# A change to a kernel

A Trainium2 kernel in raw Bass. Each change is traced through the code before it is run; then its result is given, and at the end why.

## The inputs

The reference program's inputs, by name, type and shape:

~~~text
L0_attn_x: float32 [16, 256, 128]
L0_attn_w_qkv: float32 [128, 384]
L0_attn_w_out: float32 [128, 128]
L0_attn_b_out: float32 [128]
L0_attn_proj: float32 [16, 8, 32]
L0_ffn_router_w: float32 [8, 128]
L0_ffn_router_b: float32 [8]
L0_ffn_temperature: float32 [1]
L0_ffn_wg: float32 [8, 128, 256]
L0_ffn_wp: float32 [8, 128, 256]
L0_ffn_wo: float32 [8, 256, 128]
~~~

## The kernel

This version passes the check below. Parts that the changes do not touch are left out, as marked.

~~~python
from contextlib import ExitStack
import concourse.bass as bass
from concourse import mybir
F32 = mybir.dt.float32
F32R = mybir.dt.float32r
I32 = mybir.dt.int32
ALU = mybir.AluOpType
ACT = mybir.ActivationFunctionType
AX_X = mybir.AxisListType.X
P = 128
LN_EPS = 1e-5
DEN_EPS = 1e-6
# ... lines 13 to 16 left out
def build_program(nc, x, wqT, wkT, wv, w_out, b_out, proj, router_wT, router_b, temperature, w_expert, out):
    D = wv.shape[0]
    NT = x.shape[1] // D
    NB = NT // 2
    HEADS, F = 16, proj.shape[1]
    HD = D // HEADS
    E = router_wT.shape[1]
# ... lines 24 to 26 left out
    CH = FEAT // P
    HC = HEADS // CH
    VC = HC * HD
    AUG = VC + HC
    TOPK = 2
    ST = 256
    SLOT_TILES = (NT * P * TOPK - E) // ST + E
    LOOP = 6
    GROUP = 4
    NG = NT // GROUP
    BY_ACT = 2
    LOOP_FROM = 2
    LINKS = 8
# ... lines 40 to 45 stand in the diff
    SPARE = SLOT_TILES * ST
    TOKENS = NT * P
    slots_x = nc.dram_tensor("slots_x", [SLOT_TILES * ST, DX], F32, kind="Internal").ap()
    rows_y = nc.dram_tensor("rows_y", [SLOT_TILES * ST + TOPK * TOKENS, D], F32, kind="Internal").ap()
    with ExitStack() as ctx:
        def sb(name, shape, dt=F32):
            return ctx.enter_context(nc.sbuf_tensor(name, shape, dt))
        def sem(name):
            return ctx.enter_context(nc.semaphore(name))
        ident = sb("ident", [P, P])
        ones = sb("ones", [P, P])
        earlier = sb("earlier", [P, P])
        head_of_row = sb("head_of_row", [P, HEADS])
        chunk_mask = sb("chunk_mask", [P, AUG])
        rank_of_expert = sb("rank_of_expert", [P, E])
        tile_number = sb("tile_number", [P, SLOT_TILES, E])
        scan_keep = sb("scan_keep", [P, E, NT])
        spare_row = sb("spare_row", [P, 2 * SLOT_TILES])
        eps_tile = sb("eps_tile", [P, 1])
        zeros = sb("zeros", [P, 2 * DX])
        acc = sb("acc", [P, NT, D])
        xn = sb("xn", [P, NT, DX])
        xnT = sb("xnT", [P, NT * P])
        wqT_sb, wkT_sb, wv_sb, w_out_sb = (sb(n, [P, D]) for n in ("wqT_sb", "wkT_sb", "wv_sb", "w_out_sb"))
        b_out_sb = sb("b_out_sb", [P, D])
# ... lines 71 to 78 left out
        stats = sb("stats", [P, NT, 6])
        moments = sb("moments", [P, NT, 2])
        std = sb("std", [P, NT])
        rstd = sb("rstd", [P, NT])
        shift = sb("shift", [P, NT])
# ... lines 84 to 94 left out
        W = NT * E
        scores = sb("scores", [P, W])
        row_max, row_sum, row_ln = (sb(n, [P, NT]) for n in ("row_max", "row_sum", "row_ln"))
# ... lines 98 to 101 left out
        gate_sum, gate_inv, best_rank = (sb(n, [P, NT]) for n in ("gate_sum", "gate_inv", "best_rank"))
        top = [sb(f"top{k}", [P, NT]) for k in range(TOPK)]
        chosen = [sb(f"chosen{k}", [P, W]) for k in range(TOPK)]
        is_best, ranked, mask = (sb(n, [P, W]) for n in ("is_best", "ranked", "mask"))
        top_sum, top_inv = sb("top_sum", [P, NT]), sb("top_inv", [P, NT])
        second_weight = sb("second_weight", [P, NT])
        totals, prefix, start = (sb(n, [P, E, NT]) for n in ("totals", "prefix", "start"))
        position, picked = sb("position", [P, W]), [sb(f"picked{k}", [P, W]) for k in range(TOPK)]
        padded_i, tiles_i = sb("padded_i", [P, E], I32), sb("tiles_i", [P, E], I32)
        tiles_f, tiles_end, first_slot = (sb(n, [P, E]) for n in ("tiles_f", "tiles_end", "first_slot"))
        slot_f = [sb(f"slot_f{k}", [P, NT]) for k in range(TOPK)]
        slot_i = [sb(f"slot_i{k}", [P, NT], I32) for k in range(TOPK)]
        past = sb("past", [P, SLOT_TILES, E])
        expert_f = sb("expert_f", [P, SLOT_TILES])
        expert_i = sb("expert_i", [P, SLOT_TILES], I32)
        w_tile = [sb(f"w_tile{i}", [P, 3 * FF]) for i in range(LOOP)]
        x_tile = [sb(f"x_tile{i}", [P, 2, USED]) for i in range(LOOP)]
        w_high = [sb(f"w_high{i}", [P, 2 * FF], F32R) for i in range(2)]
        w_low = [sb(f"w_low{i}", [P, 2 * FF], F32R) for i in range(2)]
        xT_high = [sb(f"xT_high{i}", [P, ST], F32R) for i in range(2)]
# ... lines 122 to 129 stand in the diff
        ND = CH * AUG
        x_landed = [sem(f"x_landed{g}") for g in range(NG)]
        feature_weights_landed, weights_landed, zeros_landed = (
            sem(n) for n in ("feature_weights_landed", "weights_landed", "zeros_landed"))
        zeros_set, consts_set, ident_set, chunk_mask_set = (
            sem(n) for n in ("zeros_set", "consts_set", "ident_set", "chunk_mask_set"))
        stats_done, moments_done, std_done, rstd_done, shift_done = (
            sem(n) for n in ("stats_done", "moments_done", "std_done", "rstd_done", "shift_done"))
        xn_by_dve, xn_by_act = sem("xn_by_dve"), sem("xn_by_act")
        xnT_ready, xnT_copied, scores_ready, base_added = (
            sem(n) for n in ("xnT_ready", "xnT_copied", "scores_ready", "base_added"))
        diag_ready, w_feat_ready, w_feat_copied = sem("diag_ready"), sem("w_feat_ready"), sem("w_feat_copied")
        xT_staged = [sem(f"xT_staged{i}") for i in range(2)]
        z_ready, z_negmax, z_shifted, feat_ready = (
            sem(n) for n in ("z_ready", "z_negmax", "z_shifted", "feat_ready"))
        v_ready, v_copied, kv_ready, kv_masked = (sem(n) for n in ("v_ready", "v_copied", "kv_ready", "kv_masked"))
        qT_ready, qT_copied, nd_ready, den_step, att_ready = (
            sem(n) for n in ("qT_ready", "qT_copied", "nd_ready", "den_step", "att_ready"))
        attT_ready, attT_copied, proj_ready, acc_added = (
            sem(n) for n in ("attT_ready", "attT_copied", "proj_ready", "acc_added"))
        route_step = sem("route_step")
        row_shifted, row_exped, row_summed, row_lned, row_normed = (
            sem(n) for n in ("row_shifted", "row_exped", "row_summed", "row_lned", "row_normed"))
        cols_in, col_maxed, col_summed, col_lned, col_normed, rows_in = (
            sem(n) for n in ("cols_in", "col_maxed", "col_summed", "col_lned", "col_normed", "rows_in"))
        gates_exped, mask_ready, counts_ready, slots_ready, experts_ready = (
            sem(n) for n in ("gates_exped", "mask_ready", "counts_ready", "slots_ready", "experts_ready"))
# ... lines 157 to 164 stand in the diff
            sem(n) for n in ("xT_ready", "up_ready", "relu_done", "hidden_ready", "y_ready", "y_copied"))
        planes_landed = [sem(f"planes_landed{i}") for i in range(PLANES)]
        planes_added, group_added = sem("planes_added"), sem("group_added")
        out_stored = sem("out_stored")
        N_FEATURE_WEIGHTS, N_WEIGHTS = 4, 5
        def routing_tile(j):
            return (j % 2) * NB + j // 2
        def by_tile(t):
            return t[:, :].rearrange("p (i e) -> p i e", e=E)
        def wide(t, n):
            return t[:, :].unsqueeze(2).broadcast_to([P, t.shape[1], n])
        def over_tiles(t, n):
            return t[:, :].unsqueeze(1).broadcast_to([P, n, t.shape[1]])
        def qT_bank(h, route):
            return QT_BANK if h == 0 or route else ROUTE_BANK
        def late(v, n):
            return not isinstance(v, int) or v >= n
        def attend_early(engine, step):
            step(-1, -1, 1, back=False, tail=False, route=True)
            step(0, 0, 0, tail=False, route=True)
            for b in range(1, LOOP_FROM):
                step(b, b // 2, b % 2)
            with engine.Fori(LOOP_FROM // 2, EARLY // 2) as i:
                step(2 * i, i, 0)
                step(2 * i + 1, i, 1)
        def attend_late(step):
            for b in range(EARLY, NB + 1):
# ... lines 192 to 197 stand in the diff
            return t[:, :].rearrange("p (two n) -> p two n", two=2)
        def exists(k):
            return not isinstance(k, int) or k < SLOT_TILES
        def experts(engine, step):
            for k in range(LOOP):
                step(k // LOOP, k % LOOP)
            last = (SLOT_TILES - LOOP + 1) // LOOP
            with engine.Fori(1, last) as q:
                for r in range(LOOP):
                    step(q, r)
            for k in range(LOOP * last, SLOT_TILES):
                step(k // LOOP, k % LOOP)
        block = ctx.enter_context(nc.Block())
        @block.sync
        def _(sp):
            for g in range(NG):
                cols = slice(g * GROUP * D, (g + 1) * GROUP * D)
                sp.dma_start(acc[:, g * GROUP:(g + 1) * GROUP, :].rearrange("p j d -> p (j d)"),
                             x[:, cols]).then_inc(x_landed[g], 16)
            for dst, src in ((wv_sb[:, :], wv), (w_out_sb[:, :], w_out), (b_out_sb[:, :], b_out.broadcast_to([P, D])),
                             (router_b_sb[:, :], router_b.broadcast_to([P, E])),
                             (temp_sb[:, :], temperature.broadcast_to([P, 1]))):
                sp.dma_start(dst, src).then_inc(weights_landed, 16)
            sp.wait_ge(zeros_set, 1)
            ZR = ST * SLOT_TILES // P
            for r in range(0, ZR, 2):
                rows = slots_x.rearrange("(p r) d -> p (r d)", p=P)
                sp.dma_start(rows[:, r * DX:(r + 2) * DX], zeros[:, :]).then_inc(zeros_landed, 16)
            def stage(f_half, par):
                f = 2 * f_half + par
                sp.wait_ge(z_ready, 4 * (f - 1))
                sp.wait_ge(v_ready, f - 1)
                cols = bass.ds(f * (2 * P), 2 * P)
                sp.dma_start(xT_stage[par][:, :], xnT[:, cols]).then_inc(xT_staged[par], 16)
            sp.wait_ge(xnT_copied, NG)
            with sp.Fori(LOOP_FROM // 2, EARLY // 2) as i:
                stage(i, 1)
                stage(i + 1, 0)
            expert_reg = sp.alloc_register("expert_reg")
# ... lines 237 to 243 stand in the diff
            def load_weights(k, q, r):
                sp.reg_load(expert_reg, expert_i[0:1, bass.ds(k, 1)])
                e = bass.ds(sp.snap(expert_reg, min_val=0, max_val=E - 1), 1)
                if late(k, LOOP):
                    sp.wait_ge(y_ready, k - LOOP + 1)
                sp.dma_start(w_tile[r][:, :], w_expert[e, :, :].rearrange("a p n -> (a p) n"))\
                    .then_inc(w_landed[r], 16)
            def expert_step(q, r):
                weights, rows = ahead(LOOP - 1, q, r), ahead(4, q, r)
                if exists(weights[0]) and late(weights[0], LOOP):
                    load_weights(*weights)
                if exists(rows[0]):
                    load_rows(*rows)
            sp.wait_ge(experts_ready, 1)
            for k in range(LOOP):
                load_weights(*ahead(k, 0, 0))
            for i in range(2):
                sp.wait_ge(scattered[i], 16 * NT * TOPK // 2)
# ... lines 262 to 269 stand in the diff
                    sp.wait_ge(group_added, g - PLANES + 1)
                cols = slice(g * GROUP * D, (g + 1) * GROUP * D)
                for k in range(TOPK):
                    sp.dma_start(y_plane[k][g % PLANES][:, :], planes[k, :, cols]).then_inc(planes_landed[g % PLANES], 16)
            def store_group(g):
                sp.wait_ge(group_added, g + 1)
                sp.wait_ge(acc_added, GROUP // 2 * (g + 1))
                cols = slice(g * GROUP * D, (g + 1) * GROUP * D)
                sp.dma_start(out[:, cols], acc[:, g * GROUP:(g + 1) * GROUP, :].rearrange("p j d -> p (j d)"))\
                    .then_inc(out_stored, 16)
            for g in range(PLANES):
                load_planes(g)
            for g in range(NG):
                if g + PLANES < NG:
                    load_planes(g + PLANES)
                store_group(g)
            sp.wait_ge(out_stored, 16 * NG)
        @block.gpsimd
        def _(pool):
            def row_after(k):
                pool.iota(xn[:, :, D], pattern=[[1, NT]], base=SPARE + k * TOKENS, channel_multiplier=NT,
                          allow_small_or_imprecise_dtypes=True).then_inc(meta_set, 1)
            pool.memset(zeros[:, :], 0.0).then_inc(zeros_set, 1)
            pool.memset(xn[:, :, D:DX], 0.0).then_inc(zeros_set, 1)
# ... lines 294 to 303 left out
                               pattern=[[-1, P]], channel_multiplier=1).then_inc(ident_set, 1)
            pool.affine_select(out=head_of_row[:, :], in_=head_of_row[:, :], compare_op=ALU.is_ge, fill=0.0, base=0,
                               pattern=[[-HD, HEADS]], channel_multiplier=1).then_inc(zeros_set, 1)
            pool.affine_select(out=earlier[:, :], in_=earlier[:, :], compare_op=ALU.is_ge, fill=0.0, base=-1,
                               pattern=[[1, P]], channel_multiplier=-1).then_inc(consts_set, 1)
            pool.wait_ge(zeros_set, 7)
            pool.affine_select(out=head_of_row[:, :], in_=head_of_row[:, :], compare_op=ALU.is_ge, fill=0.0,
                               base=HD - 1, pattern=[[HD, HEADS]], channel_multiplier=-1).then_inc(ident_set, 1)
            row_after(0)
            pool.iota(spare_row[:, :], pattern=[[P, 2 * SLOT_TILES]], base=0, channel_multiplier=1,
                      allow_small_or_imprecise_dtypes=True).then_inc(consts_set, 1)
            pool.memset(scan_keep[:, :, 0:1], 0.0).then_inc(consts_set, 1)
            pool.iota(rank_of_expert[:, :], pattern=[[-1, E]], base=E, channel_multiplier=0,
# ... lines 317 to 331 stand in the diff
                pool.wait_ge(slots_ready, k + 1)
                if k == 1:
                    for i in range(2):
                        pool.wait_ge(scattered[i], 16 * NT // 2)
                    row_after(1)
                    pool.tensor_copy(in_token_order(xn, D + 1), in_routing_order(second_weight)).then_inc(meta_set, 1)
                    pool.wait_ge(meta_set, 3)
                for j in range(NT):
                    i = routing_tile(j)
# ... lines 341 to 356 stand in the diff
                                   y_plane[1][g % PLANES][:, :], ALU.add).then_inc(planes_added, 1)
        CONSTS = 9
        @block.tensor
        def _(pe):
            def feature_weights():
                pe.wait_ge(diag_ready, 1)
                diag = proj_diag[:, :, :].rearrange("p h f -> p (h f)")
                pe.matmul(bank[2][:, :], wkT_sb[:, :], diag, start=True, stop=True).then_inc(w_feat_ready, 1)
                pe.matmul(bank[3][:, :], wqT_sb[:, :], diag, start=True, stop=True).then_inc(w_feat_ready, 1)
            def keep_warm(n, free_bank):
                for _ in range(n):
                    pe.matmul(bank[free_bank][:, 0:P], ones[:, :], ones[:, :], start=True, stop=True)
            def transposes(g):
                if g >= 2:
                    pe.wait_ge(xnT_copied, g - 1)
                pe.wait_ge(xn_by_dve, g + 1)
                pe.wait_ge(xn_by_act, g + 1)
                for t in range(GROUP):
                    mm = pe.transpose(bank[g % 2][:, t * P:(t + 1) * P], xn[:, g * GROUP + t, 0:D], ident[:, :])
                mm.then_inc(xnT_ready, 1)
            def router(g):
                pe.wait_ge(xnT_copied, g + 1)
                for t in range(GROUP):
                    j = g * GROUP + t
# ... lines 381 to 388 left out
            for g in range(NG):
# ... lines 390 to 399 left out
            def z(n, f, f_half, par):
                if n == 0 and not isinstance(f, int):
                    pe.wait_ge(xT_staged[par], 16 * (f_half + par - LOOP_FROM // 2))
                if late(f, 1):
                    pe.wait_ge(z_shifted, 4 * f + n - 3)
                pe.matmul(bank[Z_BANK + n][:, :], xT(f, par, n % 2), w_feat[:, n // 2, :],
                          start=True, stop=True).then_inc(z_ready, 1)
            def v(f, par):
                if late(f, 1):
# ... lines 409 to 413 left out
            def kv(b, par):
                pe.wait_ge(feat_ready, 4 * b + 2)
                pe.wait_ge(v_copied, b + 1)
                if late(b, 1):
                    pe.wait_ge(att_ready, b)
                if isinstance(b, int) and b == EARLY:
                    pe.wait_ge(y_copied, SLOT_TILES)
# ... lines 421 to 425 left out
            def qT(h, b, par, route):
# ... lines 427 to 432 left out
                elif late(b, 2):
# ... lines 434 to 461 left out
            def route_link(n):
                part = n % 5
                if n < 0:
                    router(NG - 1)
# ... lines 466 to 483 left out
            def step(b, b_half, par, front=True, back=True, tail=True, route=False):
                f, f_half, f_par = b + 1, b_half + par, 1 - par
                link = LINKS * f if route else None
                if front:
                    z(0, f, f_half, f_par)
                elif back:
                    keep_warm(6, ROUTE_BANK)
                if route:
                    route_link(link - 1)
                if front:
                    z(1, f, f_half, f_par)
                if route:
                    for n in range(3):
                        route_link(link + n)
                    z(2, f, f_half, f_par)
                    route_link(link + 3)
                    route_link(link + 4)
                    z(3, f, f_half, f_par)
                    route_link(link + 5)
                    route_link(link + 6)
                if front:
                    v(f, f_par)
                if back:
                    kv(b, par)
                if tail:
                    attention_T(b - 1)
                if not front and back:
                    keep_warm(3, ROUTE_BANK)
                if back:
                    qT(0, b, par, route)
                if front and not route:
                    z(2, f, f_half, f_par)
                if back:
                    qT(1, b, par, route)
                if route and back:
                    route_link(link + LINKS)
                if front and not route:
                    z(3, f, f_half, f_par)
                if tail:
                    project(b - 1, last=not back, route=route)
                if not front and back:
                    keep_warm(3, Z_BANK)
                if back:
                    numden(b, par)
            pe.wait_ge(xnT_copied, NG)
            pe.wait_ge(w_feat_copied, 2)
            attend_early(pe, step)
            def rows_T(k, q, r):
                pe.wait_ge(rows_landed[r], 16 * (q + 1))
                if late(k, 2):
                    pe.wait_ge(xT_low_ready, k - 1)
                for t in range(2):
                    mm = pe.transpose(bank[r % 2][:, t * P:(t + 1) * P], x_tile[r][:, t, 0:D], ident[:, :])
                mm.then_inc(xT_ready, 1)
            def up(k, q, r):
# ... lines 539 to 541 left out
                if late(k, 2):
# ... lines 543 to 551 left out
            def down(k, q, r):
                pe.wait_ge(hidden_ready, k + 1)
                if late(k, 2):
                    pe.wait_ge(y_copied, k - 1)
                for t in range(2):
                    for c in range(FC):
                        at = 2 * FF + c * D
                        mm = pe.matmul(bank[6 + r % 2][:, t * D:(t + 1) * D], hidden[r % 2][:, c, t * P:(t + 1) * P],
                                       w_tile[r][:, at:at + D], start=(c == 0), stop=(c == FC - 1))
                mm.then_inc(y_ready, 1)
            def expert_step(q, r):
                if exists(ahead(2, q, r)[0]):
                    rows_T(*ahead(2, q, r))
                if exists(ahead(1, q, r)[0]):
                    up(*ahead(1, q, r))
                down(*ahead(0, q, r))
            pe.wait_ge(v_copied, EARLY + 1)
            pe.wait_ge(z_shifted, 4 * (EARLY + 1))
            pe.wait_ge(acc_added, EARLY - 1)
            pe.wait_ge(att_ready, EARLY)
# ... lines 572 to 574 left out
            experts(pe, expert_step)
            attend_late(step)
        @block.scalar
        def _(act):
# ... lines 579 to 583 left out
            def root(g):
                act.wait_ge(moments_done, g + 1)
                tiles = slice(g * GROUP, (g + 1) * GROUP)
                act.activation(std[:, tiles], moments[:, tiles, 1], ACT.Sqrt, bias=eps_tile[:, :])\
                    .then_inc(std_done, 1)
            def normalise(g):
                act.wait_ge(shift_done, g + 1)
                for j in range((g + 1) * GROUP - BY_ACT, (g + 1) * GROUP):
                    ins = act.activation(xn[:, j, 0:D], acc[:, j, :], ACT.Identity, bias=shift[:, j:j + 1],
                                         scale=rstd[:, j:j + 1])
                ins.then_inc(xn_by_act, 1)
            def copy_xnT(g):
                act.wait_ge(xnT_ready, g + 1)
                act.copy(xnT[:, g * GROUP * P:(g + 1) * GROUP * P], bank[g % 2][:, :]).then_inc(xnT_copied, 1)
            for g in range(NG + 2):
                if g < NG:
                    root(g)
                if 1 <= g <= NG:
# ... lines 602 to 609 left out
            def features(n, f, par):
                act.wait_ge(z_shifted, 4 * f + n + 1)
                if late(f, 2):
# ... lines 613 to 617 left out
            def copy_v(f, par):
                act.wait_ge(v_ready, f + 1)
                if late(f, 2):
# ... lines 621 to 623 left out
            def copy_qT(h, b, route):
                act.wait_ge(qT_ready, 2 * b + h + 1)
                if late(b, 1):
                    act.wait_ge(nd_ready, b)
                act.copy(qT_sb[h][:, :], bank[qT_bank(h, route)][:, :]).then_inc(qT_copied, 1)
            def copy_attT(b):
                act.wait_ge(attT_ready, b + 1)
                if late(b, 1):
# ... lines 632 to 651 left out
            def step(b, b_half, par, front=True, back=True, tail=True, route=False):
                f, f_par = b + 1, 1 - par
                link = LINKS * f if route else None
                def links(*slots):
                    for n in slots:
                        if route:
                            route_link(link + n)
                links(0)
                if front:
                    features(0, f, f_par)
                links(1, 2)
                if front:
                    features(1, f, f_par)
                links(3, 4)
                if route:
                    features(2, f, f_par)
                    links(5, 6, 7)
                if back:
                    copy_qT(0, b, route)
                if tail:
                    copy_attT(b - 1)
                if route:
                    copy_v(f, f_par)
                if back:
                    copy_qT(1, b, route)
                if front and not route:
                    copy_v(f, f_par)
                    features(2, f, f_par)
                if front:
                    features(3, f, f_par)
            attend_early(act, step)
            def rows_high(k, q, r):
                act.wait_ge(xT_ready, k + 1)
                if late(k, 2):
# ... lines 686 to 690 left out
            def relu(k, q, r):
                act.wait_ge(up_ready, 2 * k + 1)
                if late(k, 2):
                    act.wait_ge(hidden_ready, k - 1)
                act.activation(gate_act[r % 2][:, :], bank[2 + r % 2][:, :], ACT.Relu).then_inc(relu_done, 1)
            def expert_step(q, r):
                if exists(ahead(2, q, r)[0]):
                    rows_high(*ahead(2, q, r))
                    weights_high(*ahead(2, q, r))
                if exists(ahead(1, q, r)[0]):
                    relu(*ahead(1, q, r))
# ... lines 702 to 706 left out
            experts(act, expert_step)
            attend_late(step)
        @block.vector
        def _(dve):
# ... lines 711 to 716 left out
            def statistics(g):
                dve.wait_ge(x_landed[g], 16)
                for t in range(GROUP):
                    ins = dve.bn_stats(stats[:, g * GROUP + t, :], acc[:, g * GROUP + t, :])
                ins.then_inc(stats_done, 1)
                dve.wait_ge(stats_done, g + 1)
                for t in range(GROUP):
                    ins = dve.bn_aggr(moments[:, g * GROUP + t, :], stats[:, g * GROUP + t, :])
                ins.then_inc(moments_done, 1)
            def normalise(g):
                tiles = slice(g * GROUP, (g + 1) * GROUP)
                dve.wait_ge(std_done, g + 1)
                dve.reciprocal(rstd[:, tiles], std[:, tiles]).then_inc(rstd_done, 1)
                dve.wait_ge(rstd_done, g + 1)
                dve.scalar_tensor_tensor(shift[:, tiles], moments[:, tiles, 0], -1.0, rstd[:, tiles],
                                         ALU.mult, ALU.mult).then_inc(shift_done, 1)
                for t in range(GROUP - BY_ACT):
                    j = g * GROUP + t
                    ins = dve.tensor_scalar(xn[:, j, 0:D], acc[:, j, :], moments[:, j, 0:1], rstd[:, j:j + 1],
                                            ALU.subtract, ALU.mult)
                ins.then_inc(xn_by_dve, 1)
            for g in range(NG + 1):
                if g < NG:
# ... lines 740 to 742 left out
                if g == 1:
                    dve.wait_ge(feature_weights_landed, 16 * N_FEATURE_WEIGHTS)
                    dve.wait_ge(ident_set, 2)
                    dve.tensor_tensor(proj_diag[:, :, :], over_tiles(proj_sb, HEADS), wide(head_of_row, F), ALU.mult)\
# ... lines 747 to 752 left out
            def z_shift(n, f):
                dve.wait_ge(z_negmax, 4 * f + n + 1)
                if late(f, 1):
                    dve.wait_ge(feat_ready, 4 * f + n - 3)
                dve.tensor_tensor(z_sb[n][:, :].rearrange("p (h f) -> p h f", f=F), args(n), wide(neg_max[n], F),
                                  ALU.add).then_inc(z_shifted, 1)
            def mask_kv(b, par):
                dve.wait_ge(kv_ready, b + 1)
                if late(b, 2):
                    dve.wait_ge(nd_ready, b - 1)
                dve.tensor_tensor(kv_sb[par][:, :, :], bank[KV_BANK][:, 0:CH * AUG].rearrange("p (c a) -> p c a", c=CH),
                                  over_tiles(chunk_mask, CH), ALU.mult).then_inc(kv_masked, 1)
            nd = bank[KV_BANK][:, ND:ND + 2 * CH * AUG].rearrange("p (c a) -> p c a", a=AUG)
            def denominators(b):
                dve.wait_ge(nd_ready, b + 1)
                dve.tensor_scalar(den[:, :, :], nd[:, :, VC:AUG], DEN_EPS, None, ALU.add).then_inc(den_step, 1)
            def invert(b):
                dve.wait_ge(den_step, 2 * b + 1)
                dve.reciprocal(inv_den[:, :, :], den[:, :, :]).then_inc(den_step, 1)
            def divide(b):
                dve.wait_ge(den_step, 2 * b + 2)
                if late(b, 1):
                    dve.wait_ge(attT_ready, b)
                dve.tensor_tensor(att[:, :].rearrange("p (c m d) -> p c m d", c=2 * CH, m=HC),
                                  nd[:, :, 0:VC].rearrange("p c (m d) -> p c m d", m=HC),
                                  inv_den[:, :, :].unsqueeze(3).broadcast_to([P, 2 * CH, HC, HD]), ALU.mult)\
# ... lines 779 to 786 stand in the diff
            def combine(g):
                dve.wait_ge(planes_added, g + 1)
                tiles = acc[:, g * GROUP:(g + 1) * GROUP, :].rearrange("p j d -> p (j d)")
                dve.tensor_tensor(tiles, y_plane[0][g % PLANES][:, :], tiles, ALU.add).then_inc(group_added, 1)
            own = [0]
            def settle(ins):
                own[0] += 1
                ins.then_inc(route_step, 1)
                dve.wait_ge(route_step, own[0])
            def choose(k, values):
                settle(dve.tensor_reduce(top[k][:, :], by_tile(values), AX_X, ALU.max))
                settle(dve.tensor_tensor(by_tile(is_best), by_tile(values), wide(top[k], E), ALU.is_equal))
                settle(dve.tensor_tensor(by_tile(ranked), by_tile(is_best), over_tiles(rank_of_expert, NT), ALU.mult))
                settle(dve.tensor_reduce(best_rank[:, :], by_tile(ranked), AX_X, ALU.max))
                settle(dve.tensor_tensor(by_tile(chosen[k]), by_tile(ranked), wide(best_rank, E), ALU.is_equal))
            def route_link(n):
                it, part = n // 5, n % 5
                if n < 5 * SINKHORN_ITERS:
                    if part == 0:
                        if it == 0:
                            dve.wait_ge(scores_ready, NG)
                            settle(dve.tensor_tensor(
                                by_tile(scores), bank[ROUTE_BANK][:, 0:W].rearrange("p (i e) -> p i e", e=E),
                                over_tiles(router_b_sb, NT), ALU.add))
# ... lines 811 to 819 left out
                    elif part == 1:
                        dve.wait_ge(row_exped, it + 1)
                        dve.tensor_reduce(row_sum[:, :], by_tile(row_exp), AX_X, ALU.add).then_inc(row_summed, 1)
# ... lines 823 to 830 left out
                    elif part == 4:
                        dve.wait_ge(col_lned, it + 1)
                        dve.tensor_scalar(col_log[:, :], bank[ROUTE_BANK][:, 0:W], col_negmax[:, :], col_ln[:, :],
                                          ALU.add, ALU.subtract).then_inc(col_normed, 1)
                elif n == 5 * SINKHORN_ITERS:
                    dve.wait_ge(gates_exped, 1)
                    settle(dve.tensor_reduce(gate_sum[:, :], by_tile(gate_exp), AX_X, ALU.add))
                    settle(dve.tensor_scalar(gate_sum[:, :], gate_sum[:, :], GATE_EPS, None, ALU.add))
# ... lines 839 to 841 left out
                elif n == 5 * SINKHORN_ITERS + 1:
                    settle(dve.scalar_tensor_tensor(rest[:, :], chosen[0][:, :], -4.0, gates[:, :], ALU.mult, ALU.add))
                    choose(1, rest)
                    dve.tensor_tensor(mask[:, :], chosen[0][:, :], chosen[1][:, :], ALU.add).then_inc(mask_ready, 1)
# ... lines 846 to 848 left out
            def share():
                settle(dve.tensor_tensor(top_sum[:, :], top[0][:, :], top[1][:, :], ALU.add))
                settle(dve.tensor_scalar(top_sum[:, :], top_sum[:, :], GATE_EPS, None, ALU.add))
                settle(dve.reciprocal(top_inv[:, :], top_sum[:, :]))
                dve.wait_ge(meta_set, 1)
                dve.tensor_tensor(in_token_order(xn, D + 1), in_routing_order(top[0]), in_routing_order(top_inv), ALU.mult)\
                    .then_inc(weights_set, 1)
                dve.tensor_tensor(second_weight[:, :], top[1][:, :], top_inv[:, :], ALU.mult).then_inc(weights_set, 1)
            def place():
# ... lines 858 to 860 left out
                settle(dve.tensor_tensor_scan(prefix[:, :, :].rearrange("p e i -> p (e i)"),
                                              scan_keep[:, :, :].rearrange("p e i -> p (e i)"),
                                              totals[:, :, :].rearrange("p e i -> p (e i)"), 0.0, ALU.mult, ALU.add))
                settle(dve.tensor_scalar(padded_i[:, :], prefix[:, :, NT - 1], float(ST - 1), None, ALU.add))
                settle(dve.tensor_scalar(tiles_i[:, :], padded_i[:, :], ST.bit_length() - 1, None,
                                         ALU.logical_shift_right))
                settle(dve.tensor_copy(tiles_f[:, :], tiles_i[:, :]))
                settle(dve.tensor_tensor_scan(tiles_end[:, :], ones[:, 0:E], tiles_f[:, :], 0.0, ALU.mult, ALU.add))
                settle(dve.tensor_tensor(first_slot[:, :], tiles_end[:, :], tiles_f[:, :], ALU.subtract))
                settle(dve.tensor_scalar(first_slot[:, :], first_slot[:, :], float(ST), None, ALU.mult))
                settle(dve.tensor_tensor(start[:, :, :], prefix[:, :, :], totals[:, :, :], ALU.subtract))
                settle(dve.tensor_tensor(start[:, :, :], start[:, :, :], wide(first_slot, NT), ALU.add))
                settle(dve.tensor_tensor(by_tile(position), bank[ROUTE_BANK][:, 0:W].rearrange("p (i e) -> p i e", e=E),
                                         start[:, :, :].rearrange("p e i -> p i e"), ALU.add))
                for k in range(TOPK):
                    settle(dve.tensor_tensor(picked[k][:, :], chosen[k][:, :], position[:, :], ALU.mult))
                    settle(dve.tensor_reduce(slot_f[k][:, :], by_tile(picked[k]), AX_X, ALU.add))
                    dve.tensor_copy(slot_i[k][:, :], slot_f[k][:, :]).then_inc(slots_ready, 1)
# ... lines 879 to 885 stand in the diff
                if divides:
                    denominators(b - 1)
                    invert(b - 1)
                    divide(b - 1)
                if front:
                    z_max(0, f)
                if route:
                    route_link(link)
                if front and not route:
                    z_max(1, f)
                if front:
                    z_shift(0, f)
                if route:
                    route_link(link + 1)
                    z_max(1, f)
                    route_link(link + 2)
                if front:
                    z_shift(1, f)
                if route:
# ... lines 905 to 912 stand in the diff
                    route_link(link + 4)
                if front:
                    z_shift(2, f)
                if route:
                    route_link(link + 5)
                if front:
                    z_max(3, f)
                if route:
                    route_link(link + 6)
                    z_shift(3, f)
                    route_link(link + 7)
                if back and route:
                    mask_kv(b, par)
# ... lines 926 to 933 stand in the diff
            dve.wait_ge(chunk_mask_set, 1 + 2 * HC)
            dve.wait_ge(consts_set, CONSTS)
            dve.wait_ge(weights_landed, 16 * N_WEIGHTS)
            settle(dve.tensor_scalar(temp_lim[:, :], temp_sb[:, :], 0.1, None, ALU.max))
            settle(dve.reciprocal(inv_temp[:, :], temp_lim[:, :]))
            attend_early(dve, step)
            denominators(EARLY - 1)
            invert(EARLY - 1)
            divide(EARLY - 1)
            def rows_low(k, q, r):
                dve.wait_ge(xT_high_ready, k + 1)
                dve.tensor_tensor(xT_low[r % 2][:, :], bank[r % 2][:, 0:ST], xT_high[r % 2][:, :].bitcast(F32),
                                  ALU.subtract).then_inc(xT_low_ready, 1)
            def multiply(k, q, r):
                dve.wait_ge(relu_done, k + 1)
                dve.wait_ge(up_ready, 2 * k + 2)
                if late(k, 2):
                    dve.wait_ge(y_ready, k - 1)
                dve.tensor_tensor(hidden[r % 2][:, :, :].rearrange("p c s -> p (c s)"), bank[4 + r % 2][:, :],
# ... lines 953 to 963 stand in the diff
                dve.wait_ge(w_high_ready, k + 1)
                if late(k, 2):
                    dve.wait_ge(up_ready, 2 * k - 2)
                dve.tensor_tensor(w_low[r % 2][:, :], w_tile[r][:, 0:2 * FF], w_high[r % 2][:, :].bitcast(F32),
                                  ALU.subtract).then_inc(w_low_ready, 1)
            def expert_step(q, r):
                if exists(ahead(2, q, r)[0]):
                    rows_low(*ahead(2, q, r))
                    weights_low(*ahead(2, q, r))
                if exists(ahead(1, q, r)[0]):
                    multiply(*ahead(1, q, r))
                copy_y(*ahead(0, q, r))
            for k in range(2):
# ... lines 977 to 987 stand in the diff
    import concourse.bacc as bacc
    from concourse.bass_utils import run_bass_kernel_spmd
    x = np.asarray(L0_attn_x)
    B, T, D = x.shape
    NT = B * T // P
    w_qkv = np.asarray(L0_attn_w_qkv)
    wg, wp, wo = (np.asarray(a) for a in (L0_ffn_wg, L0_ffn_wp, L0_ffn_wo))
    E, _, FF = wg.shape
    wo_rows = wo.reshape(E, FF // P, P, D).transpose(0, 2, 1, 3).reshape(E, P, FF // P * D)
    arrays = {
        "x_dram": x.reshape(NT, P, D).transpose(1, 0, 2).reshape(P, NT * D),
        "wqT_dram": w_qkv[:, 0:D].T,
        "wkT_dram": w_qkv[:, D:2 * D].T,
        "wv_dram": w_qkv[:, 2 * D:3 * D],
        "w_out_dram": np.asarray(L0_attn_w_out),
        "b_out_dram": np.asarray(L0_attn_b_out).reshape(1, D),
        "proj_dram": np.asarray(L0_attn_proj).reshape(D, -1),
# ... lines 1005 to 1012 left out
    out = nc.dram_tensor("out_dram", (P, NT * D), F32, kind="ExternalOutput").ap()
# ... lines 1014 to 1016 left out
    return got.reshape(P, NT, D).transpose(1, 0, 2).reshape(B, T, D)
~~~

## The check

Each version is built for the chip and then run in the instruction-level simulator with its race detector on. The run must end, and the outputs must be finite and agree with the reference within bounds. A version can fail by a data race, a semaphore race, a deadlock, NaN or inf, wrong values, a read of memory that it has not written, or a refusal by the build. The simulator fills memory that was never written with NaN and refuses most reads of bytes that still belong to an earlier tile.

## Change 1, to the kernel above

~~~diff
--- before.py
+++ after.py
@@ -40,6 +40,8 @@
     LAST_LINKS = 2
     EARLY = 12
     PER_BATCH = 6
+    LEAD = 6
+    YR = 16
     DX = D + 16
     USED = D + 2
     PLANES = 3
@@ -122,8 +124,8 @@
         xT_low = [sb(f"xT_low{i}", [P, ST], F32R) for i in range(2)]
         gate_act = [sb(f"gate_act{i}", [P, FC * ST]) for i in range(2)]
         hidden = [sb(f"hidden{i}", [P, FC, ST]) for i in range(2)]
-        y_tile = [sb(f"y_tile{i}", [P, 2, D]) for i in range(LOOP)]
-        row_i = [sb(f"row_i{i}", [P, 2], I32) for i in range(LOOP)]
+        row_f = sb("row_f", [P, SLOT_TILES, 2])
+        row_i = sb("row_i", [P, SLOT_TILES, 2], I32)
         y_plane = [[sb(f"y_plane{k}_{i}", [P, GROUP * D]) for i in range(PLANES)] for k in range(TOPK)]
         bank = [ctx.enter_context(nc.psum_tensor(f"bank{i}", [P, 512], F32)) for i in range(8)]
         V_BANK, Z_BANK, QT_BANK, KV_BANK, ROUTE_BANK = 0, 1, 5, 6, 7
@@ -157,8 +159,8 @@
         scattered = [sem(f"scattered{i}") for i in range(2)]
         w_landed = [sem(f"w_landed{i}") for i in range(LOOP)]
         rows_landed = [sem(f"rows_landed{i}") for i in range(LOOP)]
-        y_sent = [sem(f"y_sent{i}") for i in range(LOOP)]
-        meta_set, weights_set = sem("meta_set"), sem("weights_set")
+        y_sent = [sem(f"y_sent{i}") for i in range(YR)]
+        meta_set, weights_set, row_set = sem("meta_set"), sem("weights_set"), sem("row_set")
         w_high_ready, w_low_ready, xT_high_ready, xT_low_ready = (
             sem(n) for n in ("w_high_ready", "w_low_ready", "xT_high_ready", "xT_low_ready"))
         xT_ready, up_ready, relu_done, hidden_ready, y_ready, y_copied = (
@@ -192,6 +194,8 @@
                 step(b, b // 2, b % 2, front=b + 1 < NB, back=b < NB)
         def ahead(n, q, r):
             return LOOP * q + r + n, q + (r + n) // LOOP, (r + n) % LOOP
+        def y_tile(r, t):
+            return xn[:, 2 * (r % YR) + t, 0:D]
         def in_token_order(t, col):
             return t[:, :, col].rearrange("p (n two) -> p two n", two=2)
         def in_routing_order(t):
@@ -237,7 +241,7 @@
             xs = slots_x.rearrange("(k t p) d -> k p t d", t=2, p=P)
             def load_rows(k, q, r):
                 if late(k, LOOP):
-                    sp.wait_ge(y_sent[r], 2 * 16 * q)
+                    sp.wait_ge(y_copied, k - LOOP + 1)
                 sp.dma_start(x_tile[r][:, :, :],
                              xs[bass.ds(k, 1), :, :, 0:USED].rearrange("a p t d -> (a p) t d"))\
                     .then_inc(rows_landed[r], 16)
@@ -262,8 +266,8 @@
             for k in range(4):
                 load_rows(*ahead(k, 0, 0))
             experts(sp, expert_step)
-            for r in range(LOOP):
-                sp.wait_ge(y_sent[r], 2 * 16 * len(range(r, SLOT_TILES, LOOP)))
+            for r in range(YR):
+                sp.wait_ge(y_sent[r], 2 * 16 * len(range(r, SLOT_TILES, YR)))
             planes = rows_y[SPARE:SPARE + TOPK * TOKENS, :].rearrange("(k p j) d -> k p (j d)", k=TOPK, p=P)
             def load_planes(g):
                 if g >= PLANES:
@@ -317,15 +321,16 @@
                       allow_small_or_imprecise_dtypes=True).then_inc(consts_set, 1)
             pool.iota(tile_number[:, :, :], pattern=[[1, SLOT_TILES], [0, E]], base=0, channel_multiplier=0,
                       allow_small_or_imprecise_dtypes=True).then_inc(consts_set, 1)
+            def add_base(n):
+                j = n // 2
+                if n % 2 == 0:
+                    pool.tensor_tensor(acc[:, j, :], acc[:, j, :], xn[:, j, 0:D], ALU.add).then_inc(base_added, 1)
+                else:
+                    pool.wait_ge(base_added, n)
+                    pool.tensor_tensor(acc[:, j, :], acc[:, j, :], b_out_sb[:, :], ALU.add).then_inc(base_added, 1)
             pool.wait_ge(weights_landed, 16 * N_WEIGHTS)
-            for g in range(NG):
-                tiles = acc[:, g * GROUP:(g + 1) * GROUP, :]
-                pool.wait_ge(xn_by_dve, g + 1)
-                pool.wait_ge(xn_by_act, g + 1)
-                pool.tensor_tensor(tiles, tiles, xn[:, g * GROUP:(g + 1) * GROUP, 0:D], ALU.add)\
-                    .then_inc(base_added, 1)
-                pool.wait_ge(base_added, 2 * g + 1)
-                pool.tensor_tensor(tiles, tiles, over_tiles(b_out_sb, GROUP), ALU.add).then_inc(base_added, 1)
+            pool.wait_ge(xn_by_dve, NG)
+            pool.wait_ge(xn_by_act, NG)
             pool.wait_ge(zeros_landed, 16 * (ST * SLOT_TILES // P // 2))
             pool.wait_ge(weights_set, TOPK)
             for k in range(TOPK):
@@ -341,16 +346,19 @@
                     n = k * NT + j
                     if n >= 2:
                         pool.wait_ge(scattered[n % 2], 16 * (n // 2))
-                    pool.wait_ge(z_shifted, 4 * LOOP_FROM + 4 * n // PER_BATCH)
+                    pool.wait_ge(z_shifted, 4 * LOOP_FROM - LEAD + 4 * n // PER_BATCH)
                     pool.indirect_dma_start(slots_x, bass.IndirectOffsetOnAxis(slot_i[k][:, i:i + 1], 0),
                                             xn[:, j, :], None).then_inc(scattered[n % 2], 16)
+                    add_base(n)
             def send_rows(k, q, r):
                 pool.wait_ge(y_copied, k + 1)
                 for t in range(2):
-                    pool.indirect_dma_start(rows_y, bass.IndirectOffsetOnAxis(row_i[r][:, t:t + 1], 0),
-                                            y_tile[r][:, t, :], None).then_inc(y_sent[r], 16)
+                    pool.tensor_copy(row_i[:, k, t:t + 1], row_f[:, k, t:t + 1]).then_inc(row_set, 1)
+                    pool.wait_ge(row_set, 2 * k + t + 1)
+                    pool.indirect_dma_start(rows_y, bass.IndirectOffsetOnAxis(row_i[:, k, t:t + 1], 0), y_tile(r, t), None)\
+                        .then_inc(y_sent[r], 16)
             for k in range(SLOT_TILES):
-                send_rows(k, k // LOOP, k % LOOP)
+                send_rows(k, k // YR, k % YR)
             for g in range(NG):
                 pool.wait_ge(planes_landed[g % PLANES], 2 * 16 * (g // PLANES + 1))
                 pool.tensor_tensor(y_plane[0][g % PLANES][:, :], y_plane[0][g % PLANES][:, :],
@@ -779,8 +787,7 @@
                     .then_inc(att_ready, 1)
             def add_projection(b):
                 dve.wait_ge(proj_ready, b + 1)
-                if not late(b, 1):
-                    dve.wait_ge(base_added, 2 * NG)
+                dve.wait_ge(base_added, 4 * b + 4)
                 tiles = acc[:, bass.ds(2 * b, 2), :]
                 dve.tensor_tensor(tiles, bank[QT_BANK][:, 0:2 * P].rearrange("p (t d) -> p t d", t=2), tiles, ALU.add)\
                     .then_inc(acc_added, 1)
@@ -879,7 +886,7 @@
                 settle(dve.tensor_tensor(past[:, :, :], tile_number[:, :, :], over_tiles(tiles_end, SLOT_TILES), ALU.is_ge))
                 settle(dve.tensor_reduce(expert_f[:, :], past[:, :, :], AX_X, ALU.add))
                 dve.tensor_scalar(expert_i[:, :], expert_f[:, :], float(E - 1), None, ALU.min).then_inc(experts_ready, 1)
-            def step(b, b_half, par, front=True, back=True, tail=True, route=False, groups=()):
+            def step(b, b_half, par, front=True, back=True, tail=True, route=False):
                 f = b + 1
                 link = LINKS * f if route else None
                 divides = tail and not (isinstance(b, int) and b == EARLY)
@@ -905,8 +912,6 @@
                     route_link(link + 3)
                 if back and not route:
                     mask_kv(b, par)
-                for g in groups:
-                    combine(g)
                 if front:
                     z_max(2, f)
                 if route:
@@ -926,8 +931,6 @@
                     for n in range(LAST_LINKS):
                         route_link(link + LINKS + n)
                 if tail:
-                    if groups:
-                        dve.wait_ge(group_added, groups[-1] + 1)
                     add_projection(b - 1)
                 if front and not route:
                     z_shift(3, f)
@@ -953,11 +956,11 @@
                                   gate_act[r % 2][:, :], ALU.mult).then_inc(hidden_ready, 1)
             def copy_y(k, q, r):
                 dve.wait_ge(y_ready, k + 1)
-                if late(k, LOOP):
-                    dve.wait_ge(y_sent[r], 2 * 16 * q)
-                dve.tensor_tensor(row_i[r][:, :], x_tile[r][:, :, D], spare_row[:, bass.ds(2 * k, 2)], ALU.max)
+                if late(k, YR):
+                    dve.wait_ge(y_sent[k % YR], 2 * 16 * (k // YR))
+                dve.tensor_tensor(row_f[:, k, :], x_tile[r][:, :, D], spare_row[:, 2 * k:2 * k + 2], ALU.max)
                 for t in range(2):
-                    ins = dve.tensor_scalar(y_tile[r][:, t, :], bank[6 + r % 2][:, t * D:(t + 1) * D],
+                    ins = dve.tensor_scalar(y_tile(k, t), bank[6 + r % 2][:, t * D:(t + 1) * D],
                                             x_tile[r][:, t, D + 1:D + 2], None, ALU.mult)
                 ins.then_inc(y_copied, 1)
             def weights_low(k, q, r):
@@ -977,11 +980,13 @@
                 rows_low(k, 0, k)
                 weights_low(k, 0, k)
             multiply(0, 0, 0)
-            experts(dve, expert_step)
+            for k in range(SLOT_TILES):
+                expert_step(k // LOOP, k % LOOP)
             def late_step(b, b_half, par, front, back):
-                groups = {EARLY + 2: (0, 1, 2), EARLY + 3: (3, 4, 5), EARLY + 4: (6, 7)}
-                step(b, b_half, par, front=front, back=back, groups=groups.get(b, ()))
+                step(b, b_half, par, front=front, back=back)
             attend_late(late_step)
+            for g in range(NG):
+                combine(g)
 def kernel(L0_attn_x, L0_attn_w_qkv, L0_attn_w_out, L0_attn_b_out, L0_attn_proj, L0_ffn_router_w, L0_ffn_router_b,
            L0_ffn_temperature, L0_ffn_wg, L0_ffn_wp, L0_ffn_wo):
     import numpy as np
~~~

### Trace

1. The hunks in order.
 - Constants `LEAD = 6`, `YR = 16`.
 - `y_tile` and per-slot `row_i` buffers go; `row_f` and `row_i` become `[P, SLOT_TILES, 2]`.
 - `y_sent` grows to 16 semaphores; `row_set` is new.
 - `y_tile(r, t)` becomes `xn[:, 2 * (r % YR) + t, 0:D]`.
 - `load_rows` waits on `y_copied` instead of `y_sent`; SP's final `y_sent` waits run over `YR`.
 - Pool's base add is split into 64 `add_base(n)` calls interleaved with the scatters; the scatter's `z_shifted` threshold drops by 6.
 - `send_rows` converts `row_f` to `row_i` on Pool.
 - `add_projection` waits `base_added >= 4 * b + 4` each time.
 - `groups` leaves `step`, with its `group_added` wait; `combine` runs last.
 - `copy_y` uses the new buffers; DVE's expert loop is unrolled.

2. Sizes. The old groups reached 7, so NG = 8, NT = 32, NB = 16. `2 * 15 + 1 = 31` is xn's last tile. `SLOT_TILES` is `(8192 - E) // 256 + E`, above 31, so y slots are reused. SBUF falls: `y_tile` freed 12 * D * 4 bytes per partition, while the two row buffers add under 1 KiB. The 11 extra semaphores leave the visible count below the 256 on the core, of which some are reserved.

3. Do scatters still read xn when `copy_y(0)` overwrites tiles 0 and 1? SP waits `scattered[i] >= 16 * NT * TOPK // 2` = 512 on both semaphores, the full count of 32 DMAs each. Only then does `load_rows(0)` run; `rows_landed[0]` leads to PE's transpose, up, down, `y_ready`, and `dve.wait_ge(y_ready, k + 1)`. All scatters, metadata columns included, precede any y write. Transposes of xn precede `xnT_copied`, far earlier.

4. Can `add_base` read xn after it is overwritten? `add_base(2j)` reads tile j. For j = 30, n = 60: `add_base(61)` waits `base_added >= 61`, so 60 is complete before scatter 63 is issued, and step 3's chain closes it. For j = 31, n = 62: Pool issues `add_base(62)`, then scatter 63, then waits 63. `copy_y(15)` writes tiles 30 and 31 with no `y_sent` wait, as `late(15, 16)` is false. PE's `acc_added >= 11` implies only base 44. The link is therefore Pool's queue: `add_base(62)` before scatter 63, whose completion SP awaits. The Trainium skill states that the GpSimd queue is strict FIFO (GPSIMD is per-Q7 strict FIFO), and that SWDGE descriptors are written by two Q7 cores. It also warns that consecutive Pool instructions are no barrier between cores, so cores 2 to 7 could in principle lag. In time, fifteen expert tiles pass between them, but no semaphore proves it. This stays a possible race, depending on how the detector treats a DMA issued behind a Pool read.

5. Are acc accesses ordered between Pool and DVE? n = 4b to 4b+3 cover tiles 2b and 2b+1, exactly what `add_projection(b)` touches. b = 0 waits 4, b = 11 waits 48, b = 15 waits 64, the total. Each odd n waits for all n earlier increments; even n touches a new tile. Increments all come from one engine in order, so a count of 4b+4 is met by the intended four. The earlier readers of acc finished through `xn_by_dve >= NG` and `xn_by_act >= NG`.

6. Can the new interleave deadlock? In step b, DVE needs base 4b before its add, so scatter 4b-1 must have been issued. That one waits `z_shifted >= 2 + 4(4b-1)//6`: 4 at b = 1, 18 at b = 6 (2 + 92//6 = 17, corrected), 30 at b = 11. `z_shift(2, f)` has already been issued by then, giving 4b+7: 11, 31, 51. All exceed the need. n = 63 waits 2 + 42 = 44, below the 52 of the early phase. `slots_ready` comes from `place`. The link that calls it is left out, but `step(0, route=True)` ends the printed routing links, one step ahead of the first `add_projection`. Second-half scatters also wait for first-half scatters, whose completion, once issued, depends only on DMA.

7. Can x_tile be overwritten too early? `load_rows(6)` waits `y_copied >= 1`. `copy_y(0)` reads metadata D and D+1 from `x_tile[0]`, and its last instruction carries the increment. PE's transpose preceded `y_ready`. No DMA reads x_tile now, so dropping the `y_sent` wait is sound. SP issues `load_rows(k+4)` at step k, waiting `y_copied >= k-1`, no cycle.

8. y slot reuse. `copy_y(16)` waits `y_sent[0] >= 32`: both DMAs of k = 0 at 16 each. `copy_y(32)` waits 64. The next pair on that semaphore is issued only after the corresponding `y_copied`. Pool reaches `send_rows` after 64 scatters, whose thresholds step 6 closed. SP's final counts, `32 * len(range(r, SLOT_TILES, 16))`, match.

9. row_f and row_i. DVE writes `row_f[:, k, :]` as fp32, then two `tensor_scalar` calls, the last incrementing `y_copied`; VectorE is strict FIFO. Pool waits k+1, copies one column to I32, increments `row_set`, waits `2k+t+1`, then issues the DMA: 1 for the first, 2 for the second, 2 * SLOT_TILES at the end. Row numbers are below 2^24, exact in fp32. Each column is written once, so no reuse hazard exists. Operands are SBUF only, legal for GpSimd. `y_tile` reads `0:D`, matching rows_y's width.

10. Late `combine`. The removed `group_added` wait protected `add_projection` after an earlier combine; now every projection precedes every combine. Is `combine(7)` ordered after `add_projection(15)` on tiles 30, 31? It waits `planes_added >= 8`. Plane load 7 waits `group_added >= 5`, so `combine(4)`, issued after the projection on the same FIFO queue, has completed. `combine(6)` touches tiles 24 to 27, whose projections ran at steps 13 and 14, followed by waited `den_step` work. The VectorE warning about adjacent read-after-write is met by these waits.

11. End of the kernel. Loads 0 to 2 need nothing; load 3 waits combine 0, and so on, while Pool waits `planes_landed`. Stores wait both `group_added` and `acc_added`. The sum in acc is still x + xn + bias + projection + planes, so values hold.

12. Unrolled DVE experts. `ahead(n, k // 6, k % 6)` yields integers; `y_tile(k, t)`, `k // YR` and `y_sent[k % YR]` require that and receive it. Other engines keep their Fori with unchanged counts. `late(k, 2)` becomes an exact test.

13. Weighing. No certain fault was found. The riskiest new access is `copy_y` writing xn, closed by SP's full `scattered` waits for all scatters and for tiles 0 to 30 of the base add. Tile 31's read by `add_base(62)` rests on Pool's queue order ahead of scatter 63, leaving a residual data race. The forecast is a pass, with that race as the main alternative.

Verdict before the run: it passes the check (chance of passing: 73 in 100).

### Result

The version failed with a data race.

~~~text
RaceCondition: Single-core race (core 0)
WRITE(xn) without proper synchronization with prior op READ(xn) which is Pool instruction #152, but this WRITE is only synchronized with Pool instructions through #148.
Prior Instruction I-951 :  PL TensorTensor out=[dt.float32@acc_set+3968:[[4096, 128], [1, 128]]] in=[dt.float32@acc_set+3968:[[4096, 128], [1, 128]], dt.float32@xn_set+4464:[[4608, 128], [1, 128]]] op=AluOpType.add  update:S[base_added]++1
Current Instruction I-3873 : DVE TensorScalarPtr out=[dt.float32@xn_set+4464:[[4608, 128], [1, 128]]] in=[dt.float32@bank7_set+128:[[512, 128], [1, 128]], dt.float32@x_tile3_set+259:[[260, 128], [1, 1]]] op0=AluOpType.mult reverse0=False op1=AluOpType.bypass reverse1=False apply_transpose=False is_tensor_scalar_addr=False is_scalar_tensor_tensor=False is_tensor_tensor_scan=False negate_second_output=False  update:S[y_copied]++1
~~~

## Trying a fix

Step 4 found it: `xn_set+4464` is tile 31, read by `add_base(62)` (I-951, Pool #152) and written by `copy_y(15)` (I-3873). Synchronization reaches only #148. `copy_y` needs a `base_added` wait at each tile's first reuse, because a scatter's completion does not prove the read.

~~~diff
--- before.py
+++ after.py
@@ -959,4 +959,6 @@
                 if late(k, YR):
                     dve.wait_ge(y_sent[k % YR], 2 * 16 * (k // YR))
+                else:
+                    dve.wait_ge(base_added, 4 * k + 4)
                 dve.tensor_tensor(row_f[:, k, :], x_tile[r][:, :, D], spare_row[:, 2 * k:2 * k + 2], ALU.max)
                 for t in range(2):
~~~

For k below `YR`, `4 * k + 4` counts all four base adds on tiles 2k and 2k+1; at k = 15 it is 64, their total. Those adds precede `send_rows`, and their last `z_shifted` threshold, 44, lies below the early phase's 52, so no cycle arises. Later slots keep their `y_sent` waits. No memory or semaphore is added. The main risk is a hidden fault in the late combines or left-out lines. Chance of passing: 88 in 100.

The patched version passed the check.

The run confirms that the added wait removes the reported race without a deadlock; the patched version was not run on a chip. The patch cures the fault and keeps the change whole. "at each tile's first reuse" is too wide: tiles 0 to 30 were already ordered, so only the wait at k = 15 supplies missing order. There 63 would suffice, since `add_base(63)` does not read xn.

## Why change 1 failed

The message reports that no order reaches from `add_base(62)` to the write, and the Trainium skill's GPSIMD page gives the rule: a Pool instruction's completion gates only what waits on its semaphore and does not hold back the next one. Before the change, y had its own buffers, and the first `add_projection` waited for all `2 * NG` base adds. Whether a chip could show the fault, with fifteen expert tiles of distance, is unclear.

The trace in hindsight. Step 4 reached the exact pair, then let it go: "The link is therefore Pool's queue: `add_base(62)` before scatter 63". The same step cited the warning that refutes this, and called the gap dependent on the detector. Step 13 then ranked it below a pass as "a residual data race".

The printed code was enough. `pool.wait_ge(base_added, n)` with n = 63 stands after scatter 63, so SP's wait for the scatters does not carry it. No later edge runs from Pool to DVE before `copy_y(15)`: `load_rows` now waits on `y_copied`, and `late(15, 16)` is false. DVE's own last `base_added` wait before the experts is 44.

Step 4's claim that the wait for 61 covers tile 30 holds, and step 6's thresholds, with its correction to 17, recount correctly.

To carry over. When a change overwrites a buffer that a Pool compute instruction reads or writes, find a wait that proves that instruction complete and is ordered before the overwrite; the completion of a DMA issued after it on Pool does not count unless Pool made such a wait or an explicit drain before issuing the DMA.
